# A change to a kernel

A Trainium2 kernel in Tile. Each change is traced through the code before it is run; then its result is given, and at the end why.

## The inputs

From the reference program:

~~~python
kernel_name = 'mk_gnn_resnorm_d1_gnn_r8_2b60a8'
~~~

The reference program's inputs, by name, type and shape:

~~~text
x: float32 [1250, 512]
src: int32 [40000]
dst: int32 [40000]
edge_attr_3: float32 [40000, 3]
edge_weight: float32 [40000]
L0_gnn_W1: float32 [128, 128]
L0_gnn_b1: float32 [128]
L0_gnn_W2: float32 [20, 384]
L0_gnn_b2: float32 [384]
L0_gnn_W3: float32 [128, 384]
L0_gnn_b3: float32 [384]
L0_gnn_U: float32 [128, 128]
L0_gnn_V: float32 [128, 128]
L0_gnn_Wu1: float32 [256, 128]
L0_gnn_bu1: float32 [128]
L0_gnn_Wu2: float32 [128, 384]
L0_gnn_bu2: float32 [384]
~~~

## The kernel

This version passes the check below. Parts that the changes do not touch are left out, as marked.

~~~python
import itertools
import math
from contextlib import ExitStack
import numpy as np
import concourse.bass as bass
import concourse.tile as tile
from concourse import mybir
from concourse._compat import with_exitstack
F32 = mybir.dt.float32
F16 = mybir.dt.float16
BF16 = mybir.dt.bfloat16
F32R = mybir.dt.float32r
# ... lines 13 to 16 left out
PSUM = bass.MemoryType.PSUM
P = 128
# ... lines 19 to 21 left out
N_RBF = 20
# ... lines 23 to 26 left out
FEAT = 32
BIAS_ROWS = 65
CARRY = 4
CHUNK = 512
# ... lines 31 to 33 left out
MARGIN = 8
# ... lines 35 to 71 left out
):
    nc = tc.nc
    n_nodes, width = x.shape
    n_edges = src.shape[0]
    NB = -(-n_nodes // P)
# ... lines 77 to 79 left out
    NCP = NGR * CPG
# ... lines 81 to 84 left out
    sh.n_nodes, sh.width, sh.n_edges, sh.NB, sh.tail = n_nodes, width, n_edges, NB, tail
    sh.NCH, sh.NGR, sh.NCP = NCH, NGR, NCP
    const = ctx.enter_context(tc.tile_pool(name="const", bufs=1))
# ... lines 88 to 94 left out
    front = front_scope.enter_context(tc.tile_pool(name="front", bufs=1))
    ps_front = front_scope.enter_context(tc.tile_pool(name="ps_front", bufs=1, space=PSUM))
    front_scope.enter_context(tc.manual_schedule())
    full = n_edges // CHUNK
    rest = n_edges - full * CHUNK
# ... lines 100 to 125 left out
        for _ in range(n):
# ... lines 127 to 226 left out
        turn_tiles(ps.tile([P, TPC, P], F32, name="tp", bufs=bufs), t, col, per, to)
# ... lines 228 to 238 left out
    def turn_s(blocks):
        tp = ps_front.tile([P, 4 * P], F32, name="xs", bufs=2)
# ... lines 241 to 246 left out
    def inner_layer(s_t, blocks):
        step = blocks[1] - blocks[0]
# ... lines 249 to 254 left out
    sh.bias = const.tile([BIAS_ROWS, V + 2 * C], BF16, name="bias")
# ... lines 256 to 259 left out
        for row in range(32, BIAS_ROWS, 32):
# ... lines 261 to 267 left out
        for room, blocks in enumerate(((1, 2, 3, 4), (5, 6, 7, 8), (0, 9)))
# ... lines 269 to 289 left out
    ends = front.tile([NCP, 2], F32)
# ... lines 291 to 342 left out
def load_nodes(engine, sh, to, first, end, cols, at=0):
# ... lines 344 to 369 left out
    nc.scalar.activation(wave, turn, AF.Sin, scale=TWO_PI)
# ... lines 371 to 383 left out
def second_table(tc, sh):
    nc = tc.nc
    NB, width, x1, ident = sh.NB, sh.width, sh.x1, sh.ident
    with tc.tile_pool(name="upd1", bufs=1) as one, tc.tile_pool(
        name="upd2", bufs=1
    ) as two, tc.tile_pool(name="ps_upd", bufs=1, space=PSUM) as ps_upd:
# ... lines 390 to 395 left out
        for b in range(NB):
            tp = ps_upd.tile([P, 4, P], F32, name="tp", bufs=2)
# ... lines 398 to 413 left out
            vv_p = ps_upd.tile([P, 3, C], F32)
# ... lines 415 to 424 left out
        for b in range(NB):
            np_ = ps_upd.tile([P, P], F32, name="tp", bufs=2)
# ... lines 427 to 441 left out
            row = two.tile([P, width], F32)
# ... lines 443 to 455 left out
def normalize(tc, sh, pool, row, y, low, high, node):
    nc = tc.nc
    stats = pool.tile([P, 6], F32, name="stats")
    nc.vector.bn_stats(stats, row)
    moments = pool.tile([P, 2], F32, name="moments")
    nc.vector.bn_aggr(moments, stats)
    scale = pool.tile([P, 1], F32, name="scale")
# ... lines 463 to 470 left out
def first_table(tc, sh):
    nc = tc.nc
    NB = sh.NB
    with tc.tile_pool(name="node1", bufs=1) as one, tc.tile_pool(
        name="node2", bufs=2
    ) as two, tc.tile_pool(name="ps_node", bufs=2, space=PSUM) as ps_node:
        s_t = one.tile([C, NB * P], F32)
        h_t = one.tile([C, NB * P], F32)
        for b0 in range(0, NB, 4):
            n = min(4, NB - b0)
            cols = slice(b0 * P, (b0 + n) * P)
            tp = ps_node.tile([P, 4 * P], F32)
# ... lines 483 to 492 left out
            table_row(nc, sh, pp, b, two.tile([P, V + 2 * C], F32, name="row"))
# ... lines 494 to 501 left out
def windowed(tc, sh):
    nc = tc.nc
    NB, NGR, NCH, width = sh.NB, sh.NGR, sh.NCH, sh.width
# ... lines 505 to 507 left out
    BANK = 512
    EPG = TPC * CPG
    CASTS = 2
# ... lines 511 to 521 left out
    NT = len(batches)
# ... lines 523 to 540 left out
    with tc.tile_pool(
        name="msg", bufs=4
    ) as pool, tc.manual_schedule(), ExitStack() as banks:
# ... lines 544 to 553 left out
        eps = pool.tile([P, 1], F32, name="eps", bufs=1)
# ... lines 555 to 600 left out
        def work():
            return ps_work.tile([P, BANK], F32, name="work")
# ... lines 603 to 626 left out
        def make_turns(g, n, part):
# ... lines 628 to 635 left out
            elif part in (1, 2):
                for k in range(part - 1, min(part, n)):
                    cols = slice(k * N_RBF * EPG, (k + 1) * N_RBF * EPG)
# ... lines 639 to 665 left out
        def turn_basis(g):
            tp = work()
# ... lines 668 to 705 left out
        def distances(t):
            g, i = batches[t]
            onehots[t] = pool.tile([P, CPG, P], F16, name="one", bufs=3)
            for j in tiles(g, i):
                e = g * EPG + i * CPG + j
                nc.scalar.activation(
                    onehots[t][:, j, :], number[:, :P], AF.Abs, bias=low[:, e : e + 1]
                )
        def mark_sources(t):
            g, i = batches[t]
            for j in tiles(g, i):
                e = g * EPG + i * CPG + j
                one = onehots[t][:, j, :]
                nc.scalar.activation(
                    one, one, AF.Relu, scale=less[:, e : e + 1], bias=worth[:, e : e + 1]
# ... lines 721 to 723 left out
        def new_banks(name, sizes):
# ... lines 725 to 727 left out
            return [
                of.tile([P, n, BANK], F32, name=f"{name}_{k}") for k, n in enumerate(sizes)
# ... lines 730 to 732 left out
        def edge_factors(t):
            g, i = batches[t]
            for j in tiles(g, i):
                rows = slice(j * FEAT, j * FEAT + N_RBF + 1)
                made = nc.tensor.matmul(
                    made_in[t][:, j, :V], turned[g][rows, i, :], sh.w2_sb[rows, :],
# ... lines 739 to 741 left out
        def messages(t):
            g, i = batches[t]
            msg = rows_of.pop(t)
# ... lines 745 to 775 left out
        def add_messages(t):
            g, i = batches[t]
            if i == 0:
                aggs[g] = ps_sum.tile([P, width], F32, name="agg")
            agg, msg, js = aggs[g], msgs.pop(t), tiles(g, i)
            for j in js:
                nc.tensor.matmul(
                    agg[j * WIN : (j + 1) * WIN, :], hots[t][:, j, :],
                    msg[:, j, :width], start=(i == 0), stop=False, skip_group_check=True,
                )
            for c in range(3):
                for j in js:
                    nc.tensor.matmul(
                        agg[j * WIN : (j + 1) * WIN, c * C : (c + 1) * C],
                        spread[t][:, j, c, :], msg[:, j, width:],
                        start=False, stop=(i == last_tile(g, j) and c == 2),
                        skip_group_check=True,
                    )
        def count_links(t):
# ... lines 795 to 797 left out
            adj, one, pair, js = adjs[g], onehots.pop(t), pairs.pop(t), tiles(g, i)
            to = adj[:, : PARTS * REACH].rearrange("s (p n) -> s p n", n=REACH)
            if i == 0 and g:
                nc.tensor.matmul(
                    to[:, :, : REACH - GSPAN], ident, passed.pop(g),
                    start=True, stop=False, skip_group_check=True,
                )
            for j in js:
                m = lanes(g, i, j)
                at = j * SHARE
                nc.tensor.matmul(
# ... lines 809 to 811 left out
                    skip_group_check=True,
                )
        def close_group(g):
            agg, rows = aggs.pop(g), group_rows(g)
            if g % 2 == 0:
                assert rows == P
                sums[g] = pool.tile([P, width], F32, name="sums_0", bufs=1)
                nc.scalar.copy(sums[g], agg)
            else:
                own = min(rows, KEPT)
                nc.scalar.copy(sums[g][:own, :], agg[:own, :])
            if g < NGR - 1:
                close_links(g)
            if g % 2 and g + 2 < NGR:
                assert rows == P
                sums[g + 2] = pool.tile([P, width], F32, name="sums_1", bufs=2)
                nc.scalar.copy(sums[g + 2][P - WIN :, :], agg[P - WIN :, :])
        def clear_unused(g):
            rows = group_rows(g)
            if rows < KEPT:
                assert rows == P - WIN
                nc.vector.memset(sums[g][rows:KEPT, :], 0.0)
        def close_links(g):
            adj = links(g)
            if g + 1 < NGR:
                passed[g + 1] = pool.tile([P, PARTS, REACH - GSPAN], F32, name="passed", bufs=1)
                nc.scalar.copy(passed[g + 1], adj[:, :, GSPAN:])
            high = pool.tile([P, PARTS, GSPAN], F32, name="high", bufs=1)
            nc.scalar.activation(
                high, adj[:, :, :GSPAN], AF.Identity, scale=1.0 / PACK, bias=sh.shifts[:, 0:1]
            )
            nc.scalar.activation(kept(g, 1), high, AF.Identity, bias=sh.shifts[:, 1:2])
        def kept(g, h):
            return by_group[:, h, :, g * GSPAN : (g + 1) * GSPAN]
        def low_counts(g):
            nc.vector.scalar_tensor_tensor(
                kept(g, 0), kept(g, 1), -PACK, links(g)[:, :, :GSPAN], op0=ALU.mult, op1=ALU.add
            )
            del adjs[g]
        passed = {}
        def reach(g):
            return tiles(g, 0)[-1] * SHARE + WIN
        def links(g):
            return adjs[g][:, : PARTS * REACH].rearrange("s (p n) -> s p n", n=REACH)[:, :, : reach(g)]
        x1s = {}
        blks = {}
# ... lines 858 to 864 stand in the diff
            )
        node_x = sh.node_x
        def fetch_nodes(b):
            rows = sh.n_nodes + MARGIN - b * P
            nc.gpsimd.memset(node_x[rows // 32 * 32 :, :], 0.0)
            load_nodes(nc.sync, sh, node_x[:, None, :], b, b + 1, slice(0, width), b)
        QUARTER = P // 4
        def fetch_part(b, k):
            low, high, node = places(sh, b)
            first, end = max(low, k * QUARTER), min(high, (k + 1) * QUARTER)
            at_node = node + first - low
            for i, j in by_sixteen(end - first):
# ... lines 877 to 883 left out
        def keep_part(b, k):
            rows = slice(k * QUARTER, (k + 1) * QUARTER)
            after_factors(nc.sync.dma_start(
                resid[b * P + rows.start : b * P + rows.stop, :], sh.h_t[rows, :width]
            ))
        def take_block(b):
            blk, xb = blks.pop(b), node_x
# ... lines 891 to 895 left out
            )
            nc.vector.tensor_add(x1[:, V:], xb[:, V:], blk[:, V:])
            x1s[b] = x1
        def keep_rest(b):
            both = sh.h_t[:, :width]
            nc.vector.tensor_add(both, x1s[b], node_x)
            if b == NB - 1:
                rest[b] = both
# ... lines 904 to 910 stand in the diff
                )
            x_t = pool.tile([P, 4, P], F32, name="x_t", bufs=1)
            nc.scalar.copy(x_t.rearrange("p i n -> p (i n)"), tp)
            upd[b] = [x_t]
        def times_u(b):
            x_t = upd[b][0]
            vu_p = work() if b < NB - 1 else ps_sum.tile([P, BANK], F32, name="adj")
            for i in range(3):
                nc.tensor.matmul(
                    vu_p[:, i * C : (i + 1) * C], x_t[:, i, :], sh.u_sb, start=True, stop=True,
                )
            vu = pool.tile([P, V], F32, name="vu", bufs=1)
            nc.scalar.copy(vu, vu_p[:, :V])
# ... lines 924 to 930 stand in the diff
                )
            square = pool.tile([P, V], F32, name="square", bufs=1)
            nc.scalar.activation(square, vv_p[:, :V], AF.Square)
            vv = vv_p[:, :V]
            if b < NB - 1:
                vv = pool.tile([P, V], F32, name="vv", bufs=1)
                nc.scalar.copy(vv, vv_p[:, :V])
            upd[b].extend((vv, square))
        def over_parts(out, flat, first):
            parts = flat.rearrange("p (c k) -> p k c", k=3)
            for k in range(3):
                lhs, rhs = (parts[:, k, :], ident) if first else (ident, parts[:, k, :])
                nc.tensor.matmul(out, lhs, rhs, start=(first and k == 0), stop=(k == 2))
        def add_parts(b):
            flat = upd[b].pop()
            total = pool.tile([P, C], F32, name="s1", bufs=1)
            nc.vector.tensor_reduce(
                total, flat.rearrange("p (c k) -> p c k", k=3), AX.X, ALU.add
            )
            upd[b].append(total)
        def lengths(b):
            square = upd[b].pop()
            tp = work()
            if b in by_vector:
                nc.tensor.transpose(tp[:, :P], square, ident)
            else:
                over_parts(tp[:, :P], square, True)
            upd[b].append(tp)
        def ready_root():
            nc.scalar.activation(rooted, quarter, AF.Sqrt)
        def ready_curve():
            nc.scalar.activation(rooted, quarter, AF.Silu)
        def root(b):
            tp = upd[b].pop()
            n_t = pool.tile([C, P], F32, name="n_t", bufs=1)
            nc.scalar.activation(n_t, tp[:, :P], AF.Sqrt)
            upd[b].append(n_t)
        def hidden(b):
            x_t, vu, vv, n_t = upd[b]
            hp = work()
# ... lines 971 to 973 left out
        def curve(b):
            hp = upd[b][0]
            h_t = pool.tile([C, P], F32, name="h_t", bufs=1)
            nc.scalar.activation(h_t, hp[:, :P], AF.Silu, bias=sh.bu1_sb)
            upd[b] = upd[b][1:] + [h_t]
        def layer(out, h_t, h, stop):
            bias = sh.bias[:, V + h * C : V + (h + 1) * C]
            nc.tensor.matmul(out, sh.ones_r, bias, start=True, stop=False)
            nc.tensor.matmul(out, h_t, sh.wu2_sb[:, h, :], start=False, stop=stop)
        def factors(b):
            vu, vv, h_t = upd[b]
            sp = work()
            if b == NB - 1:
                nc.tensor.matmul(sp[:, : 2 * C], sh.ones_r, sh.bias[:, V:], start=True, stop=False)
# ... lines 988 to 994 left out
            upd[b].append(sp)
            if b < NB - 2:
                keep_scale(b)
        def keep_scale(b):
            sp = upd[b].pop()
            s1 = pool.tile([P, C], F32, name="s1", bufs=1)
            nc.scalar.copy(s1, sp[:, :C])
            upd[b].append(s1)
        def factors_of_s(b):
            upd[b][0] = layer_of_s(upd[b][0])
        def layer_of_s(h_t):
            sp = work()
            layer(sp[:, :C], h_t, 1, True)
            return sp
        def scale_row(b):
            vu, vv, h_t, s1 = upd[b]
            row = x1s[b][:, :V]
            nc.vector.tensor_mul(
                row.rearrange("p (c k) -> p c k", k=3),
# ... lines 1014 to 1016 left out
        def dot_ahead(b):
# ... lines 1018 to 1021 left out
            nc.vector.tensor_reduce(
                dot, prod.rearrange("p (c k) -> p c k", k=3), AX.X, ALU.add
# ... lines 1024 to 1036 left out
        def end_row(b):
            h_t, prod = upd.pop(b)
            s = x1s[b][:, V:]
            if b == NB - 1:
# ... lines 1041 to 1043 left out
                ended.append(
# ... lines 1045 to 1050 left out
            sp = work()
            layer(sp[:, :C], h_t, 1, False)
            over_parts(sp[:, :C], prod, False)
            nc.scalar.copy(x1s[b][:, V:], sp[:, :C])
        def part_row(b, k):
            cols = slice(0, width if b < NB - 1 else V)
            to = upper[:, b, cols]
            if k == 0:
                nc.scalar.copy(to, x1s[b][:, cols])
            else:
                nc.vector.tensor_sub(lower[:, b, cols], x1s[b][:, cols], to.bitcast(F32))
        accs, rest, ended = {}, {}, []
        KEPT_APART = 4
        in_factors = (1, 3, 5, 2)
        out_banks = {}
# ... lines 1066 to 1074 stand in the diff
            return to.rearrange("p h f -> p (h f)").rearrange("p (n f) -> p n f", f=width)
        def rows_from(ap, first, n):
            return ap[first * P : (first + n) * P, :].rearrange("(n p) f -> p n f", p=P)
        def load_begun(first):
# ... lines 1079 to 1086 stand in the diff
        def load_rest():
            to = five_rows()
            nc.sync.dma_start(to[:, :KEPT_APART, :], rows_from(resid, 0, KEPT_APART))
            for b in range(KEPT_APART):
                rest[b] = to[:, b, :]
        def add_begun(bs):
            for b in bs:
                for part in partial.pop(b):
                    behind_rows(nc.gpsimd.tensor_add(rest[b], rest[b], part))
        def behind_rows(made):
            if ended:
                tc.add_manual_dep(
                    made.ins, ended[0].ins.name, sync,
                    reason="so that DVE ends the last rows with no other engine at its ports",
                )
        casts = {}
        def cast_counts(copy, name, bufs, size, blocks):
            to = pool.tile([P, size, P], F32R, name=name, bufs=bufs)
            n = 0
            for begin, end, b, wide in blocks:
                m = (end - begin) * wide
                view = counts[:, begin:end, b * P : (b + wide) * P]
                if wide > 1:
                    assert end == begin + 1
                    view = view.rearrange("s a (b n) -> s (a b) n", n=P)
                cast = copy(to[:, n : n + m, :], view)
                behind_rows(cast)
                for k in range(m):
                    casts[(begin, b + k) if wide > 1 else (begin + k, b)] = to[:, n + k, :]
                n += m
        def products(acc, b, first, end, start, stop):
            for a in range(first, end):
                for k, rows in enumerate((upper, lower)):
# ... lines 1120 to 1126 stand in the diff
            b, begin, end = chain
            if a == begin:
                accs[b] = ps_sum.tile([P, BANK], F32, name="begun")
            products(accs[b], b, a, a + 1, a == begin, a == end - 1)
            if a == end - 1 and b < NB - 2:
                copy_begun(b, chain)
# ... lines 1133 to 1139 stand in the diff
        def store_begun(chain, to):
            n = row_order.index(chain)
            nc.sync.dma_start(spilled[n * P : (n + 1) * P, :], to)
        def join_rest(chain):
            to = rest.pop(chain[0])
            nc.vector.tensor_add(to, to, sh.h_t[:, :width])
            store_begun(chain, to)
        def join_kept(b):
            nc.gpsimd.tensor_add(rest[b], rest[b], sh.h_t[:, :width])
        def add_out(b, first, end):
# ... lines 1150 to 1188 stand in the diff
                    sh.out[node + i : node + j, cols], row[low + i : low + j, cols]
                )
        last_step = {}
        for t, (g, _) in enumerate(batches):
            last_step[g] = t
        first, early, late, dve, mid, amid = {}, {}, {}, {}, {}, {}
        def at(when, step, rank, fn, *args):
            when.setdefault(step, []).append((rank, fn, args))
        for g in range(NGR):
            end = last_step[g] + 1
            at(early, end, 0, close_group, g)
            if g == NGR - 1:
                at(dve, end - 4, 9, clear_unused, g)
                at(early, end, 0.3, close_links, g)
# ... lines 1203 to 1209 stand in the diff
                at(early, t, 5, mark_sources, t + 1)
        for g in range(1, NGR, 2):
            base, n = 4 * g - 4, min(2, NGR - g)
            if base:
                at(amid, base - 3, 4, make_turns, g, n, 0)
            else:
                at(dve, 0, 4, make_turns, g, n, 0)
            at(dve, max(0, base - 2), 5, make_turns, g, n, 1)
            at(dve, base - 1 if base else 1, 6, make_turns, g, n, 2)
            at(*((early, base + 1, 5.5) if base else (dve, 1, 7)), make_turns, g, n, 3)
            at(amid, base + 2, 5, make_basis, g)
            at(first, base + 3, 1, turn_basis, g)
            if n > 1:
                at(amid, base + 4, 4, make_basis, g + 1)
                at(early, base + 5, 1, turn_basis, g + 1)
        begins, ends = [], {}
        for b in range(NB):
            begin = last_step[2 * b + 1] + 1
            begins.append(begin)
            if b < NB - 1:
                assert begin == 8 * b + 8
                at(late, begin, 1, sum_block, b, 0)
                at(first, begin + 1, 1, sum_block, b, 1)
                links_at = (
                    (dve, 1, 1, take_block), (dve, 2, 6, keep_rest), (early, 3, 6, turn_nodes),
                    (early, 4, 1, times_u), (late, 4, 1, times_uv), (late, 5, 1, lengths),
                    (first, 6, 3, root), (late, 6, 1, hidden), (first, 7, 1, curve),
                    (late, 7, 1, factors), (dve, 8, 1, scale_row), (dve, 9, 3, dot_row),
                )
                last = (early, 10, 6)
                if b == NB - 2:
                    links_at = (
                        (dve, 1, 1, take_block), (dve, 2, 6, keep_rest), (early, 2, 1, turn_nodes),
                        (early, 3, 1, times_u), (late, 3, 1, times_uv), (late, 4, 1, lengths),
                        (early, 5, 6, root), (early, 6, 1, hidden), (early, 6, 6, curve),
                        (first, 8, 5, factors), (first, 8, 6, keep_scale), (first, 8, 7, scale_row),
                        (first, 8, 8, dot_row), (early, 8, -1, factors_of_s),
                    )
                    last = (early, 8, -0.8)
                elif b == NB - 3:
                    last = (late, 10, 1)
            else:
                at(early, begin, 0.1, sum_block, b, 0)
                at(early, begin, 0.35, sum_block, b, 1)
                links_at = (
                    (dve, 0, 3, take_block), (dve, 2, 4, keep_rest), (early, 1, 6, turn_nodes),
                    (early, 2, 1, times_uv), (late, 2, 1, times_u), (late, 3, 1, lengths),
                    (first, 4, 3, root), (early, 4, 1, hidden), (first, 5, 1, curve),
                    (early, 5, 1, factors), (dve, 6, 1, scale_row),
# ... lines 1259 to 1261 left out
            if b in by_vector:
                if b < NB - 1:
                    at(first, begin + 4, 0, add_parts, b)
                    at(early, begin + 8, -0.9, add_parts, b)
                else:
                    at(dve, begin + 2, 3, add_parts, b)
                    at(dve, begin + 2, 3.5, dot_ahead, b)
            if b < NB - 1:
                for k in range(4):
                    at(mid, begin - 5 + k, 1, fetch_part, b, k)
            else:
                at(dve, begin - 3, 9, fetch_nodes, b)
            if b < KEPT_APART:
                for k in range(4):
                    at(mid, begin + 7 + k // 2, 2, keep_part, b, k)
            for when, step, rank, fn in links_at:
                at(when, begin + step, rank, fn, b)
            when, step, rank = last
            if begin + step < NT:
                ends[b] = end = begin + step
                at(when, end, rank, end_row, b)
                parts = (first, end + 1, 2), (dve, end + 1, 6)
            else:
                ends[b] = end = begin + step
# ... lines 1286 to 1299 stand in the diff
        for b, _, end in sorted(chains):
            begun[b] = end
        units = [(chain, a) for chain in chains for a in range(*chain[1:])]
        slots = (
            (0, early), (0, late), (1, late), (2, early), (2, late), (3, early), (3, late),
            (4, early), (4, late), (5, late), (6, late), (7, early), (7, late), (7, late),
        )
        after = 0
        free_slots = [(8 * c + step, when) for c in range(3, NB) for step, when in slots]
        for chain, a in units:
            ready = max(ends[a] + 2, last_step[2 * chain[0] + 1] + 3, after)
            while free_slots[0][0] < ready:
                free_slots.pop(0)
            step, when = free_slots.pop(0)
            if a == chain[1]:
                block = (a, chain[2], chain[0], 1)
                at(dve, step - 1, 9, cast_counts, nc.scalar.copy, "cast", CASTS, NB - 1, [block])
            at(when, step, 8, begin_out, chain, a)
# ... lines 1318 to 1374 stand in the diff
                fn(*args)
        att_r = sh.att_r
        def turn_u():
            tp = work()
            nc.tensor.transpose(tp[:, :C], sh.u_sb, ident)
            ut = pool.tile([C, P], F32, name="n_t", bufs=1)
            nc.scalar.copy(ut, tp[:, :C])
            upd["ut"] = ut
        def make_uv():
            tp = work()
            nc.tensor.matmul(tp[:, :C], upd.pop("ut"), sh.v_sb, start=True, stop=True)
            nc.scalar.copy(uv_sb, tp[:, :C])
        at(late, 1, 1, turn_u)
        at(late, 2, 1, make_uv)
        def turn_attr(k, tp):
            sh.turn_tiles(tp, att_r, k, 3, sh.attr[:, :, :, k])
# ... lines 1391 to 1402 left out
        ps_sum = banks.enter_context(tc.tile_pool(name="ps_sum", bufs=1, space=PSUM))
        [eb] = new_banks("eb", [CPG])
        made_in.update({t: eb for t in range(NT - 3)})
        all_links = ps_sum.tile([P, BANK], F32, name="adj")
        fades_at = spare_columns(all_links)
        turn_basis(0)
        for k in range(3):
            to = (
                ps_sum.tile([P, BANK], F32, name=("agg", "begun")[k]) if k < 2 else work()
# ... lines 1412 to 1414 left out
        for g in range(1 + FADES, NGR, FADES):
            at(early, 4 * g - 3, 6, bring_fades, g)
# ... lines 1417 to 1423 left out
        behind = set(amid) - {last + 1 for last in last_step.values()}
        for t in range(max(*first, *early, *late, *dve, *mid) + 1):
            if t < NT:
                messages(t)
            if t == NT - 4:
                assert all(len(tiles(*batches[u])) == CPG // 2 for u in range(NT - 3, NT))
                made_in[NT - 3], made_in[NT - 2] = new_banks("halves", [CPG // 2] * 2)
                made_in[NT - 1] = made_in[NT - 3]
            if t == NT - 1:
                out_banks.update(zip(in_factors, new_banks("out", [1] * CPG), strict=True))
# ... lines 1434 to 1438 left out
            run(early, t)
# ... lines 1440 to 1444 left out
                gather(t + ahead, made if t + ahead < NT - 2 else None)
            if t in behind:
                count_links(t - 1)
            run(mid, t)
            run(late, t)
            run(dve, t)
        soon_out = 0, 1, 2
# ... lines 1452 to 1471 stand in the diff
def _general(ctx, tc, sh):
    nc = tc.nc
    n_edges, width, NB = sh.n_edges, sh.width, sh.NB
    lane, ident = sh.lane, sh.ident
    nc.vector.memset(sh.xt[:, NB - 1, :], 0.0)
    nc.scalar.dma_start(
        sh.xt[:, : NB - 1, :], sh.x[: (NB - 1) * P, :].rearrange("(b p) f -> p b f", p=P)
# ... lines 1479 to 1481 left out
    EP = max(p for p in range(1, P + 1) if n_edges % p == 0)
    EJ = n_edges // EP
    NG = n_edges // (GROUP * P) + NB
    NT = NG * GROUP
    edges = ctx.enter_context(tc.tile_pool(name="edges", bufs=1))
    sh.bu2_sb = edges.tile([P, 2, C], F32, name="bu2_sb")
    for h, first in ((0, 0), (1, 2 * C)):
# ... lines 1489 to 1498 left out
    sort_pool = sort_scope.enter_context(tc.tile_pool(name="sort", bufs=1))
# ... lines 1500 to 1505 left out
    assert EJ <= sh.NGR * TPC * CPG
    weight_e = sh.weight.rearrange("p g t -> p (g t)")[:EP, :EJ]
    nc.sync.dma_start(weight_e, sh.edge_weight.rearrange("(p j) -> p j", p=EP))
    before = edges.tile([P, P], F32)
    diff = sort_pool.tile([P, P], I32)
    nc.gpsimd.iota(diff, pattern=[[1, P]], base=0, channel_multiplier=-1)
    nc.vector.tensor_scalar(before, diff, 0.0, None, op0=ALU.is_gt)
# ... lines 1513 to 1538 left out
    assert EJ <= width
    mine = sh.nodes[:EP, : NB * EJ].rearrange("p (b j) -> p b j", b=NB)
    upto = sort_pool.tile([EP, NB, EJ], F32)
    for b in range(NB):
        nc.vector.tensor_scalar(mine[:, b, :], blk_i, float(b), None, op0=ALU.is_equal)
        nc.vector.tensor_tensor_scan(
            upto[:, b, :], ones[:EP, :EJ], mine[:, b, :], 0.0, op0=ALU.mult, op1=ALU.add
        )
    total = sort_pool.tile([EP, NB], F32)
    nc.vector.tensor_copy(total, upto[:, :, EJ - 1])
    start = edges.tile([P, NB], F32)
    end = edges.tile([P, NB], F32)
    first = sort_pool.tile([EP, NB], F32)
    with tc.tile_pool(name="ps_sort", bufs=1, space=PSUM) as ps_sort:
        rows_before = ps_sort.tile([EP, NB], F32)
        nc.tensor.matmul(rows_before, before[:EP, :EP], total, start=True, stop=True)
        count = ps_sort.tile([P, NB], F32)
        nc.tensor.matmul(count, ones[:EP, :P], total, start=True, stop=True)
        groups_i = edges.tile([P, NB], I32)
        nc.vector.tensor_scalar(groups_i, count, float(GROUP * P - 1), None, op0=ALU.add)
# ... lines 1559 to 1563 left out
        nc.vector.tensor_tensor_scan(end, ones[:, :NB], groups, 0.0, op0=ALU.mult, op1=ALU.add)
        nc.vector.tensor_sub(start, end, groups)
        nc.vector.tensor_scalar(
            first, start[:EP, :], float(GROUP * P), -1.0, op0=ALU.mult, op1=ALU.add
        )
        nc.vector.tensor_add(first, first, rows_before)
    for b in range(NB):
        nc.vector.scalar_tensor_tensor(
            upto[:, b, :], upto[:, b, :], first[:, b : b + 1], mine[:, b, :],
            op0=ALU.add, op1=ALU.mult,
        )
    slot = sort_pool.tile([EP, EJ], F32)
    nc.vector.tensor_reduce(slot, upto.rearrange("p b j -> p j b"), AX.X, ALU.add)
# ... lines 1577 to 1583 left out
    nc.vector.scalar_tensor_tensor(row_i, lane_i, float(NT), tile_i, op0=ALU.mult, op1=ALU.add)
    scatters = []
    for j in range(EJ):
# ... lines 1587 to 1594 left out
        scatters.append(st)
    keep = edges.tile([P, NG], F32)
    nc.vector.tensor_scalar(keep, group_no, start[:, 0:1], None, op0=ALU.not_equal)
    for b in range(1, NB):
        nc.vector.scalar_tensor_tensor(
            keep, group_no, start[:, b : b + 1], keep, op0=ALU.not_equal, op1=ALU.mult
        )
    last_f = edges.tile([P, NB], F32)
    nc.vector.tensor_scalar(last_f, end, -1.0, float(P), op0=ALU.add, op1=ALU.mult)
    last_i = edges.tile([P, NB], I32)
    nc.vector.tensor_scalar(last_i, last_f, sh.part, None, op0=ALU.add)
# ... lines 1606 to 1617 left out
    with tc.tile_pool(name="rbf", bufs=2) as rbf:
# ... lines 1619 to 1633 left out
        for step in range(NT + LAG):
# ... lines 1635 to 1650 left out
                    aggs[g] = ps_agg.tile([P, width], F32, name="agg")
# ... lines 1652 to 1666 left out
    with tc.tile_pool(name="msg", bufs=4) as pool, tc.tile_pool(
        name="ps_agg", bufs=2, space=PSUM
    ) as ps_agg, tc.tile_pool(name="ps_eb", bufs=4, space=PSUM) as ps_eb, tc.tile_pool(
        name="ps_bt", bufs=2, space=PSUM
    ) as ps_bt, tc.manual_schedule():
        basis_t, ebs, msgs = {}, {}, {}
        def turn_basis(g):
            tp = ps_bt.tile([P, P], F32, name="tp")
# ... lines 1675 to 1679 left out
        def edge_factors(t):
# ... lines 1681 to 1684 left out
            rows = slice(i * FEAT, i * FEAT + N_RBF + 1)
# ... lines 1686 to 1688 left out
        def begin1(t, rows_t):
# ... lines 1690 to 1695 left out
            for k in range(3):
                nc.scalar.activation(
                    along[:, k * C : (k + 1) * C], msg[:, V + C :], AF.Copy,
                    scale=slots[:, t, k : k + 1],
# ... lines 1700 to 1722 left out
    with tc.tile_pool(name="fin", bufs=3) as pool, tc.tile_pool(
# ... lines 1724 to 1763 left out
~~~

## The check

Each version is built for the chip and then run in the instruction-level simulator with its race detector on. The run must end, and the outputs must be finite and agree with the reference within bounds. A version can fail by a data race, a semaphore race, a deadlock, NaN or inf, wrong values, a read of memory that it has not written, or a refusal by the build. The simulator fills memory that was never written with NaN and refuses most reads of bytes that still belong to an earlier tile. Tile gives a tile its slot at its first write; tiles of one tag take their slots in the order in which the code first writes them, while other ready work may be reordered; a deadlock over slots is found when the kernel is built.

## Change 1, to the kernel above

~~~diff
--- before.py
+++ after.py
@@ -858,7 +858,7 @@
         def sum_block(b, k):
             if k == 0:
                 blks[b] = (
-                    work() if b < NB - 1 else ps_sum.tile([P, BANK], F32, name="begun")
+                    work() if b < NB - 1 else ps_sum.tile([P, BANK], F32, name="agg")
                 )
             nc.tensor.matmul(
                 blks[b], sh.sel[:, k, :], sums.pop(2 * b + k), start=(k == 0), stop=(k == 1)
@@ -904,7 +904,7 @@
         upd = {}
         by_vector = NB - 2, NB - 1
         def turn_nodes(b):
-            tp = work() if b < NB - 1 else ps_sum.tile([P, width], F32, name="agg")
+            tp = work() if b < NB - 1 else ps_sum.tile([P, width], F32, name="adj")
             for i in range(4):
                 nc.tensor.transpose(
                     tp[:, i * P : (i + 1) * P], x1s[b][:, i * C : (i + 1) * C], ident
@@ -924,7 +924,7 @@
             upd[b].insert(1, vu)
         def times_uv(b):
             x_t = upd[b][0]
-            vv_p = work() if b < NB - 1 else ps_sum.tile([P, BANK], F32, name="begun")
+            vv_p = work() if b < NB - 1 else ps_sum.tile([P, BANK], F32, name="agg")
             for i in range(3):
                 nc.tensor.matmul(
                     vv_p[:, i * C : (i + 1) * C], x_t[:, i, :], uv_sb, start=True, stop=True,
@@ -1066,9 +1066,11 @@
         def accumulator(b):
             if b in in_factors:
                 return out_banks[b][:, 0, :]
+            if b == NB - 2:
+                return out_banks[in_factors[0]][:, 0, :]
             if b == NB - 1:
                 return work()
-            name = {0: "agg", 7: "agg", 6: "adj", 8: "adj", 4: "begun"}[b]
+            name = {0: "begun", 7: "begun", 6: "adj", 4: "agg"}[b]
             return ps_sum.tile([P, width], F32, name=name)
         def five_rows():
             to = next(rooms)
@@ -1079,8 +1081,8 @@
             to = five_rows()
             nc.sync.dma_start(to, rows_from(spilled, first, 5))
             for k in range(5):
-                b = row_order[first + k][0]
-                if b < KEPT_APART:
+                b, at_first, _ = row_order[first + k]
+                if b < KEPT_APART or at_first:
                     partial.setdefault(b, []).append(to[:, k, :])
                 else:
                     rest[b] = to[:, k, :]
@@ -1120,7 +1122,7 @@
                     nc.tensor.matmul(
                         acc, casts[a, b], rows[:, a, :],
                         start=(start and a == first and k == 0),
-                        stop=(stop and a == end - 1 and k == 1),
+                        stop=(stop and a == end - 1 and k == 1), skip_group_check=True,
                     )
         begun, partial = {}, {}
         def begin_out(chain, a):
@@ -1133,7 +1135,7 @@
         def copy_begun(b, chain=None):
             to = pool.tile([P, width], F32, name="begun", bufs=1)
             nc.scalar.copy(to, accs.pop(b))
-            if b < KEPT_APART:
+            if b < KEPT_APART or chain is not None and chain[1]:
                 store_begun(chain, to)
             else:
                 rest[b] = to
@@ -1150,39 +1152,50 @@
             new = b not in accs
             if new:
                 accs[b] = accumulator(b)
-            products(accs[b], b, first, end, new, end == NB)
-        ending = {}
-        def end_out(b, by_vector):
-            row = rest.pop(b)
-            nc.vector.tensor_add(row, row, accs.pop(b))
+            products(accs[b], b, first, end, new, end == NB or (b, end) in pauses)
+        joined, pauses = set(), set()
+        def join_acc(b):
+            nc.vector.tensor_add(accs[b], accs[b], rest[b])
+            joined.add(b)
+        def end_out(b, moments):
+            row, acc = rest.pop(b), accs.pop(b)
+            total = acc
+            if b not in joined:
+                nc.vector.tensor_add(row, row, acc)
+                total = row
             stats = pool.tile([P, 6], F32, name="stats")
-            nc.vector.bn_stats(stats, row)
-            moments = pool.tile([P, 2], F32, name="moments")
+            nc.vector.bn_stats(stats, total)
             nc.vector.bn_aggr(moments, stats)
-            scale = pool.tile([P, 2], F32, name="scale")
-            nc.scalar.activation(scale[:, 0:1], moments[:, 1:2], AF.Sqrt, bias=eps)
-            if not by_vector:
-                nc.scalar.activation(scale[:, 1:2], moments[:, 0:1], AF.Identity, scale=-1.0)
-            ending[b] = row, scale, moments[:, 0:1]
-        def norm_out(b, queues=()):
-            row, scale, mean = ending.pop(b)
-            nc.vector.reciprocal(scale[:, 0:1], scale[:, 0:1])
-            if not queues:
-                nc.scalar.activation(scale[:, 1:2], scale[:, 1:2], AF.Identity, scale=scale[:, 0:1])
+            return b, row, total
+        def roots_of(n, moments):
+            scale = pool.tile([P, 2, 2], F32, name="scale")
+            nc.scalar.activation(scale[:, :n, 0], moments[:, :n, 1], AF.Sqrt, bias=eps)
+            return scale
+        def norm_out(rows, moments, scale):
+            n = len(rows)
+            nc.vector.reciprocal(scale[:, :n, 0], scale[:, :n, 0])
+            for k, (b, row, total) in enumerate(rows):
+                nc.gpsimd.tensor_scalar(
+                    scale[:, k, 1:2], moments[:, k, 0:1], scale[:, k, 0:1], -1.0,
+                    op0=ALU.mult, op1=ALU.mult,
+                )
+            for k, (b, row, total) in enumerate(rows):
                 nc.scalar.activation(
-                    row, row, AF.Identity, scale=scale[:, 0:1], bias=scale[:, 1:2]
-                )
-            ending[b] = row
+                    row, total, AF.Identity, scale=scale[:, k, 0:1], bias=scale[:, k, 1:2]
+                )
+                store_out(b, row, nc.sync)
+        def norm_last(rows, moments, scale, queues):
+            ((b, row, total),) = rows
+            nc.vector.reciprocal(scale[:, 0, 0:1], scale[:, 0, 0:1])
             n = len(queues)
             for k, queue in enumerate(queues):
                 cols = slice(k * width // n, (k + 1) * width // n)
                 nc.vector.tensor_scalar(
-                    row[:, cols], row[:, cols], mean, scale[:, 0:1],
+                    row[:, cols], total[:, cols], moments[:, 0, 0:1], scale[:, 0, 0:1],
                     op0=ALU.subtract, op1=ALU.mult,
                 )
-                store_out(b, queue, cols)
-        def store_out(b, queue, cols=slice(0, width)):
-            row = ending[b]
+                store_out(b, row, queue, cols)
+        def store_out(b, row, queue, cols=slice(0, width)):
             low, high, node = places(sh, b)
             for i, j in by_sixteen(high - low):
                 queue.dma_start(
@@ -1203,7 +1216,7 @@
             if end + 1 < NT:
                 at(amid, end + 1, 1, low_counts, g)
             else:
-                at(dve, end, 5, low_counts, g)
+                at(dve, end, 2.5, low_counts, g)
         for t in range(NT):
             if t + 1 < NT:
                 at(first, t, 9, distances, t + 1)
@@ -1286,14 +1299,14 @@
                 at(when, end, rank, end_row, b)
                 parts = ((dve, end - 1, 2),)
             if b == NB - 3:
-                parts = parts[0], (dve, NT - 1, 5)
+                parts = parts[0], (dve, NT - 3, 5)
             if b == NB - 2:
                 parts = (early, NT, 0.5), (dve, NT, 7)
             for k, (when, step, rank) in enumerate(parts):
                 at(when, step, rank, part_row, b, k)
         chains = (
             (0, 0, 4), (4, 0, 4), (5, 0, 5), (2, 0, 5), (3, 0, 4), (1, 0, 6),
-            (6, 0, 6), (7, 0, 7), (3, 4, 7), (0, 4, 7),
+            (6, 0, 6), (7, 0, 7), (3, 4, 7), (4, 4, 7),
         )
         row_order = sorted(chains)
         assert len(row_order) == 10
@@ -1318,57 +1331,72 @@
             after = step
             if a == chain[2] - 1:
                 after = step + 1
-                if chain[0] >= KEPT_APART:
+                if chain[0] >= KEPT_APART and not chain[1]:
                     join = after + (after % 8 == 1)
                     assert 4 <= join - last_step[2 * chain[0] + 1] <= 11
                     at(dve, join, 1, join_rest, chain)
-        last_chain = (NB - 2, 0, 5)
-        begun[NB - 2] = 5
-        assert after < NT - 5
+        last_chain = (NB - 2, 0, 8)
+        begun[NB - 2] = 8
+        assert after < NT - 5 and ends[7] + 2 == NT - 4
         at(
             dve, NT - 7, 9, cast_counts, nc.scalar.copy, "cast", CASTS, NB - 1,
-            [(0, 5, NB - 2, 1)],
+            [(0, 8, NB - 2, 1)],
         )
         for a, (step, when) in enumerate(
-            ((NT - 6, early),) * 3 + ((NT - 5, early), (NT - 4, early))
+            ((NT - 6, early),) * 3 + ((NT - 5, early),) * 2 + ((NT - 4, early),) * 2
+            + ((NT - 2, early),)
         ):
-            at(when, step, 9, begin_out, last_chain, a)
+            at(when, step, 6.5, begin_out, last_chain, a)
         at(early, NT - 2, 7, copy_begun, NB - 2)
         at(dve, NT - 2, 10, join_kept, NB - 2)
+        at(
+            dve, NT - 4, 9, cast_counts, nc.scalar.copy, "cast", CASTS, NB - 1,
+            [(begun[0], 8, 0, 1)],
+        )
+        for a, (step, when) in enumerate(
+            ((NT - 2, late), (NT - 1, early), (NT - 1, early), (NT - 1, late)), begun[0]
+        ):
+            at(when, step, 9, add_out, 0, a, a + 1)
         at(early, NT, 0.6, ready_root)
         at(early, NT - 3, 7, ready_curve)
         at(dve, NT - 4, 2, load_rest)
         for step, first_row in (NT - 2, 0), (NT - 1, 5):
             at(dve, step, 8, load_begun, first_row)
-        for when, step, rank, bs in ((dve, NT + 1, 10, (0, 1)), (first, ends[NB - 1], 8, (2, 3))):
-            at(when, step, rank, add_begun, bs)
+        for step, bs in (NT - 1, (0, 1, 2, 3)), (NT, (4,)):
+            at(dve, step, 10, add_begun, bs)
         old = NB - 1
         units = [
-            (2, 5), (5, 5), (1, 6), (2, 6), (5, 6), (1, 7), (2, 7), (3, 7), (5, 7),
-            (0, 7), (1, 8), (2, 8), (0, 8), (3, 8), (5, 8),
+            (2, 5), (1, 6), (5, 5), (3, 7), (1, 7), (2, 6), (2, 7), (5, 6),
+            (0, 8), (1, 8), (2, 8),
         ]
-        ahead_of_last = (0, 1, 2, 3, 5)
-        assert sorted(units) == [(b, a) for b in ahead_of_last for a in range(begun[b], old)]
         spare = (
-            (early, 0, 1), (late, 0, 2), (early, 1, 2), (late, 2, 1), (late, 3, 1),
-            (late, 4, 2), (early, 5, 2), (late, 5, 4),
+            (early, 0, 1), (late, 0, 1), (early, 1, 2), (late, 2, 1), (late, 3, 1),
+            (late, 4, 2), (early, 5, 2), (late, 5, 1),
         )
         left = iter(units)
         for when, step, n in spare:
             for b, a in itertools.islice(left, n):
                 at(when, NT + step, 7, add_out, b, a, a + 1)
         assert next(left, None) is None
+        for when, step, rank, b, behind_unit in (
+            (dve, NT, 2, 0, 7), (dve, NT, 7.5, 1, 6), (dve, NT, 7.6, 2, 5),
+            (dve, NT + 1, 5, 5, 5), (dve, NT + 5, 5, 3, 7),
+        ):
+            at(when, step, rank, join_acc, b)
+            pauses.add((b, behind_unit + 1))
         copy = nc.gpsimd.tensor_copy
         at(
-            dve, NT + 1, 9, cast_counts, copy, "cast_last", 1, NB + 2,
-            [(old, NB, 0, NB), (begun[7], old, 7, 1)],
-        )
-        for when, step, rank, bs in (
-            (dve, NT - 2, 9, (1, 2, 0)), (dve, NT - 2, 9, (3, 5)), (first, ends[NB - 1], 0, (6, 4)),
-            (first, ends[NB - 1], 9, (old,)), (first, ends[NB - 1], 11, (old - 1,)),
+            dve, NT, 9, cast_counts, copy, "cast_last", 1, NB + 3,
+            [(old, NB, 0, NB), (begun[7], old, 7, 1), (begun[NB - 2], old, NB - 2, 1)],
+        )
+        for when, step, rank, parts in (
+            (dve, NT - 2, 9, ((1, begun[1]), (2, begun[2]))),
+            (dve, NT - 2, 9, ((3, begun[3]), (5, begun[5]), (0, 8))),
+            (first, ends[NB - 1], 0, ((6, begun[6]), (4, begun[4]))),
+            (first, ends[NB - 1], 9, ((old, 0),)),
         ):
-            blocks = [(begun.get(b, 0), old, b, 1) for b in bs]
-            by = nc.scalar.copy if bs == (6, 4) else copy
+            blocks = [(begin, old, b, 1) for b, begin in parts]
+            by = nc.scalar.copy if parts[0][0] == 6 else copy
             at(when, step, rank, cast_counts, by, "cast", CASTS, NB - 1, blocks)
         def run(when, step):
             for _, fn, args in sorted(when.get(step, []), key=lambda task: task[0]):
@@ -1452,20 +1480,26 @@
         for k, rows in enumerate((upper, lower)):
             for b in soon_out:
                 nc.tensor.matmul(
-                    accs[b], casts[old, b], rows[:, old, :], start=False, stop=(k == 1)
-                )
-        order = (0, 1, 2, 3, 5, 6, 4, 7, old, old - 1)
-        first_out = {b: begun.get(b, 0) for b in (4, 6, 7, old - 1)} | {3: old, 5: old}
-        out_behind = {0: (3, 5, 6), 1: (4, 7, old), 6: (old - 1,)}
-        for k in range(NB):
-            if k > 1:
-                norm_out(order[k - 2])
-                store_out(order[k - 2], nc.sync)
-            end_out(order[k], k >= NB - 2)
-            for b in out_behind.get(order[k], ()):
-                add_out(b, first_out.get(b, 0), NB)
-        norm_out(order[-2], (nc.sync,))
-        norm_out(order[-1], (nc.scalar, nc.sync))
+                    accs[b], casts[old, b], rows[:, old, :], start=False, stop=(k == 1),
+                    skip_group_check=True,
+                )
+        add_out(3, 8, NB)
+        add_out(5, 7, NB)
+        for b in 6, 4:
+            add_out(b, begun[b], NB)
+        out_behind = {1: (7, old), 3: (old - 1,)}
+        before = None
+        for bs in (0, 1), (2, 3), (5, 6), (4, 7), (old,), (old - 1,):
+            moments = pool.tile([P, 2, 2], F32, name="moments")
+            rows = []
+            for k, b in enumerate(bs):
+                rows.append(end_out(b, moments[:, k, :]))
+                if k == 0 and before is not None:
+                    norm_out(*before)
+                    for b in out_behind.get(before[0][-1][0], ()):
+                        add_out(b, begun.get(b, 0), NB)
+            before = rows, moments, roots_of(len(bs), moments)
+        norm_last(*before, (nc.scalar, nc.sync))
 def general(tc, sh):
     with ExitStack() as ctx:
         _general(ctx, tc, sh)
~~~

### Trace

1. Inventory in diff order.
 - `sum_block`, `turn_nodes`, `times_uv` for the last block move between `ps_sum` tags `agg`, `adj`, `begun`.
 - `accumulator`: 0 and 7 move to `begun`, 4 to `agg`, and 8 to the bank of 1.
 - `load_begun`/`copy_begun`: a second chain of a block ≥ 4 goes through `spilled` and `partial`.
 - `products` gets `skip_group_check`.
 - `join_acc` adds `rest` into PSUM; `roots_of` and `norm_out` work on up to two blocks at a time, `end_out` and `norm_last` on one.
 - `low_counts` goes to rank 2.5, and the lower part of row 7 to NT-3.
 - The last chain (0,4,7) becomes (4,4,7); the chain of block 8 grows to 8 units.
 - New casts and early units for block 0, new unit order, `cast_last` of size NB+3, new tail order.

2. Numbers. `NB = -(-n_nodes // P)` with 1250 nodes gives NB = 10. `begin == 8 * b + 8` puts the begin of block 7 at 64, with end 74 from `(late, 10, 1)`. The new assert `ends[7] + 2 == NT - 4` then needs NT = 80, which matches ten blocks of eight steps. Does `after < NT - 5` hold? The units of (7,0,7) take 66e, 66l, 67e, 67l, 68e, 68l, 69l; (3,4,7) takes 70l, 71e, 71l; (4,4,7) takes 72e, 72l, 73l. `after` is 74, below 75.

3. Tag `begun` in PSUM. (4,4,7) is copied out at 73 late; block 8 begins at 74 early. Its unit a=7 runs at 78 early rank 6.5 and `copy_begun` at rank 7. `accs[0]` first writes at 78 late, so the slot is free. Block 7 takes the tag only after `norm_out` of pair (0,1) has read `accs[0]`: the loop calls `norm_out(*before)` before `add_out(b, ...)`. The old users, `sum_block(9)` and `times_uv(9)`, have left the tag.

4. Tag `agg`. The last aggregate is read by `close_group` at early NT rank 0; `sum_block(9)` writes at 0.1. `take_block(9)` reads it at dve NT; `times_uv(9)` writes at early NT+2. Its square, dots and sums end before the tail's `add_out(4)`. Tag `adj`: `low_counts` of the last group reads at dve NT, `turn_nodes(9)` writes at early NT+1, is copied at once, then `times_u(9)` at late NT+2, then block 6. Each handover has its last read earlier in the code.

5. Do rows exist when the units read them? Unit a=7 of block 8 at step 78 needs `lower` row 7, written at dve 77 by the moved `parts[0], (dve, NT - 3, 5)`. The (0,7) unit at late 79 follows too. Row 8 is split at NT, and its readers (0,8), (1,8), (2,8) come at NT+5.

6. Spilled rows. Sorted order is (0,0),(1,0),(2,0),(3,0),(3,4) | (4,0),(4,4),(5,0),(6,0),(7,0). `load_begun(5)` sets `rest[4]` from (4,0) and puts (4,4) in `partial[4]`. `add_begun((4,))` at NT joins them. `begun[4]` becomes 7, so the tail's `add_out(4, 7, NB)` continues. The residual enters once, through `join_rest` of (4,0), which the test `not chain[1]` keeps apart. Rest 0–3 get theirs in `load_rest` at NT-4 and partials at NT-1, before `join_acc(0)` at NT.

7. Casts, tag `cast`, two slots. The order is T1 block 8 (8 views, dve 73), T2 block 0 rows 4–7 (dve 76), T3 blocks 1, 2 (3+4=7, dve 78), T4 blocks 3, 5, 0 (2+4+1=7, dve 78), T5 blocks 6, 4 (3+2), T6 block 9 (9 views). All fit in size 9. T3 reuses T1, whose last read is 78 early.

8. T4 reuses T2, yet T2 is read by PE at 79 late, after T4's write stands in the code. Is that a cycle? T4's copies wait on GpSimd for the PE units (0,5) to (0,7). Those need `accs[0]`, T2 and rows 5–7, none made by GpSimd work queued behind T4. Behind T4 stand `join_kept`, `add_begun` and `cast_last`, whose consumers (`join_acc` at NT, `keep_rest(9)` at NT+2, later products) follow 79. No cycle. T6 waits likewise for `add_out(3, 8, NB)` and `add_out(5, 7, NB)`; they use T4 and `cast_last` only. The earlier code had the same kind of forward wait for (old-1), and the dependency graph here is acyclic on its own account.

9. `cast_last`: 10 views of row 9, then (7,7),(8,7), then (8,8): 10+2+1 = 13 = NB+3. Its reads of the last group's counts come after `close_links` (early NT) and `low_counts` (dve NT, 2.5); the cast is rank 9.

10. Coverage. Block 0: 4–7, 8, 9. Block 1: 6, 7, 8, 9. Block 2: 5–8, 9. Block 3: 7, then 8, 9. Block 5: 5, 6, then 7–9. The spare counts sum to 1+1+2+1+1+2+2+1 = 11, the number of units. The soon-out rows 0, 1, 2 receive a=9 once per half.

11. `join_acc` writes into a sum that later products continue. Does a later matmul with `start=False` keep the sum? The Trainium skill's PSUM page says VectorE writes neither set nor clear the written bits, and a matmul without the first flag adds where the bit is set. Each joined bank had its first product over all 512 columns, with start: (0,4), (1,6), (2,5), (5,5), (3,7), all before the join. So bits are set and later products add. The join has one PSUM input and one SBUF input in fp32, legal. Each pause entry matches the unit just before its join: (0,8), (1,7), (2,6), (5,6), (3,8).

12. Does block 8 corrupt bank 1? Its `add_out` follows `norm_out` of (2,3), whereas `norm_out(0,1)` read `accs[1]` one pass earlier. `start=True` then clears the bits of a bank that nobody else uses. Its partial is `rest[8]`: `chain` is None, so the copy is kept and `join_kept` adds the residual.

13. Tail operands. `norm_out` on GpSimd touches `scale` and `moments`, both SBUF. ScalarE reads `total`, which is in PSUM for the joined blocks, and writes SBUF `row`. `bn_stats` reads 512 fp32, from one bank where `total` is in PSUM. `scale[:, :n, 0]` is written by the square root before the reciprocal, and column 1 by GpSimd before ScalarE uses it. Unwritten second entries for single rows are not read, since slices stop at `n`.

14. SBUF growth is one 512-byte view; the total cannot be formed from printed lines.

15. Every suspicion closes. The riskiest access is the VectorE addition into PSUM sums that later products continue, closed by the start of each first product and by the bits ignoring VectorE; the forward cast wait at T4 comes next. The forecast is a pass, with a remainder for the unprinted pool layout.

Verdict before the run: it passes the check (chance of passing: 77 in 100).

### Result

The version passed the check. It also gave the right result on a Trainium2 chip.

## Why change 1 passed

A near version read memory that it had not written, or went out of bounds:

~~~text
RuntimeError: Attempt to read data for sbuf tensor lower_357 (id: 51) accessed memory that's uninitialized
~~~

From that version to this one (the hunks that bear on the fault; 4 others are left out):

~~~diff
--- before.py
+++ after.py
@@ -1300,5 +1300,5 @@
                 parts = ((dve, end - 1, 2),)
             if b == NB - 3:
-                parts = parts[0], (dve, NT - 1, 5)
+                parts = parts[0], (dve, NT - 3, 5)
             if b == NB - 2:
                 parts = (early, NT, 0.5), (dve, NT, 7)
@@ -1345,8 +1345,8 @@
         for a, (step, when) in enumerate(
             ((NT - 6, early),) * 3 + ((NT - 5, early),) * 2 + ((NT - 4, early),) * 2
-            + ((NT - 4, late),)
+            + ((NT - 2, early),)
         ):
-            at(when, step, 9, begin_out, last_chain, a)
-        at(early, NT - 3, 6.5, copy_begun, NB - 2)
+            at(when, step, 6.5, begin_out, last_chain, a)
+        at(early, NT - 2, 7, copy_begun, NB - 2)
         at(dve, NT - 2, 10, join_kept, NB - 2)
         at(
@@ -1355,5 +1355,5 @@
         )
         for a, (step, when) in enumerate(
-            ((NT - 3, late), (NT - 2, early), (NT - 2, late), (NT - 1, early)), begun[0]
+            ((NT - 2, late), (NT - 1, early), (NT - 1, early), (NT - 1, late)), begun[0]
         ):
             at(when, step, 9, add_out, 0, a, a + 1)
~~~

The weakest place is the lower half of row 7. `products` reads `upper` and `lower` for each `a`. With NT = 80, `parts = parts[0], (dve, NT - 3, 5)` writes the lower half in the dve list of step 77. Block 8's unit a = 7, moved to `((NT - 2, early),)`, reads it at step 78, and block 0's unit a = 7 reads it at 79 late. Writer stands before reader in the code, so Tile has a write to order each read behind.

In the near version the write was at `(dve, NT - 1, 5)`, step 79. Block 8's a = 7 stood at `((NT - 4, late),)`, step 76, and block 0's a = 7 at `(NT - 1, early)`, which runs before that step's dve list. Both reads preceded the only write. The upper half was already split at `(first, end + 1, 2)`, step 75, which fits the message naming `lower_357` alone. Block 8's read is likely the one that stopped; the message names no instruction.

Moving the write alone to step 77 would not have been enough: step 77 still follows step 76, so block 8's unit had to move too. The rule, that the products may not read never-written bytes, comes from the message; the order comes from the code.

The trace in hindsight. The forecast was right. Step 5 decided it: write at dve 77, reads at 78 early and 79 late, all recounted correctly. Step 15 ranked the VectorE addition into PSUM sums that later products continue as riskiest; the near run broke at the access step 5 had closed, so the ranking missed the demonstrated weak spot although the closure was sound. The pass settles step 8's forward wait of the casts, step 11's joins for the simulator, and step 14's unformed space sum. The chip result agrees with step 11's reading of the written bits. Step 11's "all 512 columns" and step 14 lean on left-out lines.

To carry over. When products are moved earlier in a hand-ordered schedule, place each unit's step and list against the write of every half it reads, because one half can be ready while the other is not. Moving the write earlier is enough only if it also passes the earliest reader.
